# A change to a kernel

A Trainium2 kernel in Tile for eight cores. Each change is traced through the code before it is run; then its result is given, and at the end why.

## The inputs

From the reference program:

~~~python
kernel_name = 'mk_perceiver_d1_seqx_r2_522e7c'
~~~

The reference program's inputs, by name, type and shape, before any split over the cores:

~~~text
x: bfloat16 [1, 256, 512]
ctx_1024: bfloat16 [1, 25088, 512]
L0_xattn_Wq: bfloat16 [512, 512]
L0_xattn_Wk: bfloat16 [512, 512]
L0_xattn_Wv: bfloat16 [512, 512]
L0_xattn_gq: bfloat16 [32]
L0_xattn_bq: bfloat16 [32]
L0_xattn_gk: bfloat16 [32]
L0_xattn_bk: bfloat16 [32]
L0_xattn_Wp: bfloat16 [512, 512]
L0_xattn_bp: bfloat16 [512]
L0_attn_qkv_w: bfloat16 [512, 1536]
L0_attn_qkv_b: bfloat16 [1536]
L0_attn_out_w: bfloat16 [512, 512]
L0_attn_out_b: bfloat16 [512]
L0_ffn_ln_g: bfloat16 [512]
L0_ffn_ln_b: bfloat16 [512]
L0_ffn_router_w: bfloat16 [512, 8]
L0_ffn_up_W: bfloat16 [8, 512, 2048]
L0_ffn_up_b: bfloat16 [8, 2048]
L0_ffn_down_W: bfloat16 [8, 2048, 512]
L0_ffn_down_b: bfloat16 [8, 512]
L0_ffn_spec0_W: bfloat16 [2, 2048, 2048]
L0_ffn_spec0_b: bfloat16 [2, 2048]
L0_ffn_ln0_g: bfloat16 [2, 2048]
L0_ffn_ln0_b: bfloat16 [2, 2048]
L0_ffn_spec1a_W: bfloat16 [2, 2048, 1024]
L0_ffn_spec1a_b: bfloat16 [2, 1024]
L0_ffn_spec1b_W: bfloat16 [2, 1024, 2048]
L0_ffn_spec1b_b: bfloat16 [2, 2048]
L0_ffn_ln1_g: bfloat16 [2, 2048]
L0_ffn_ln1_b: bfloat16 [2, 2048]
L0_ffn_spec2_W: bfloat16 [2, 2048, 2048]
L0_ffn_spec2_b: bfloat16 [2, 2048]
~~~

## The kernel

This version passes the check below. Parts that the changes do not touch are left out, as marked.

~~~python
from contextlib import ExitStack
import ml_dtypes
import numpy as np
import concourse.bass as bass
from concourse import mybir
BF = mybir.dt.bfloat16
F32 = mybir.dt.float32
I32 = mybir.dt.int32
ACT = mybir.ActivationFunctionType
OP = mybir.AluOpType
ALL = ("core_a", "core_b", "hbm")
GRP = [list(range(8))]
AX = mybir.AxisListType.X
# ... lines 14 to 22 left out
        s[p + n] = (None, ALL)
    return s
def kernel(tc, ins, outs):
    nc = tc.nc
    V, S, P, G, D = nc.vector, nc.scalar, nc.tensor, nc.gpsimd, nc.sync
    pid = nc.sync.partition_id()
    f = lambda n: ins["L0_ffn_" + n]
    xa = lambda n: ins["L0_xattn_" + n]
    la = lambda n: ins["L0_attn_" + n]
    x, ctx, out = ins["x"], ins["ctx_1024"], outs[0]
# ... lines 33 to 45 stand in the diff
    es = ExitStack()
    with es:
        W = es.enter_context(tc.sbuf_pool(name="persist", bufs=1))
        def T(shape, dt=BF, name=None):
            return W.tile(shape, dt, name=name)
        def rsqrt(pool, xin, yout, shape, iters, tag, flat=False):
            y = pool.tile(shape, F32, name=tag + "_y", tag=tag + "_y")
            t = pool.tile(shape, F32, name=tag + "_t", tag=tag + "_t")
            fl = (lambda a: a.rearrange("p a b -> p (a b)")) if flat else (lambda a: a)
            xin, yout, y, t = fl(xin), fl(yout), fl(y[:]), fl(t[:])
            V.tensor_scalar(y.bitcast(I32), xin.bitcast(I32), -0.5, float(0x5F3759DF), OP.mult, OP.add)
            for i in range(iters):
                V.scalar_tensor_tensor(t, y, -0.5, y, OP.mult, OP.mult)
                V.tensor_mul(t, t, xin)
                V.scalar_tensor_tensor(yout if i == iters - 1 else y, t, 1.5, y, OP.add, OP.mult)
        wpT = T([128, 4, 512], name="wpT")
        warm = T([128, 512], name="warm")
        eps = T([128, 2], F32, name="eps")
        ones = T([128, 128], name="ones")
        xown = T([32, 512], name="xown")
# ... lines 66 to 81 stand in the diff
        ones5 = T([128, 128], name="ones5")
        mw = {n: T([128, 8 if n in ("up", "down") else 2, k, w], name=n) for n, k, w in
              (("up", 4, 256), ("spec1a", 16, 128), ("spec0", 16, 256), ("spec1b", 8, 256), ("spec2", 16, 256), ("down", 2, 512))}
        R = {}
        es.enter_context(tc.manual_schedule(engines={mybir.EngineType.PE, mybir.EngineType.DVE, mybir.EngineType.Pool,
                                                     mybir.EngineType.Activation, mybir.EngineType.SP}))
        st1 = ExitStack()
        A = st1.enter_context(tc.sbuf_pool(name="s1", bufs=1))
        wkv = A.tile([128, 4, 2, 512], BF, name="wkv")
        qT = [A.tile([128, 2, 256], BF, name="qT%d" % j) for j in range(2)]
        PS = st1.enter_context(tc.psum_pool(name="ps1", bufs=1))
        mtn = iter(range(1000))
        def mt(bank, dt=F32, name="mt"):
            return PS.tile([128, 512] if dt == F32 else [128, 4, 128], dt, name="%s%d" % (name, mtn.__next__()), offset=2048 * bank)
        a0 = ExitStack()
        A0 = a0.enter_context(tc.sbuf_pool(name="s0", bufs=1))
        xn_ = A0.tile([128, 2, 512], BF, name="xnat")
        wk_n = A0.tile([128, 4, 512], BF, name="wk_n")
        wq_n = A0.tile([128, 4, 512], BF, name="wq_n", tag="wq_n", bufs=1)
        gr = A0.tile([4, 4, 32], BF, name="gr")
        rows = A.tile([80, 128], BF, name="rows")
        cT = [A.tile([128, 4, 512], BF, name="cT%d" % c, tag="cT%d" % c) for c in range(6)]
        cTs = A.tile([128, 4, 128], BF, name="cTs")
        V.memset(warm[:], 0.0)
        V.memset(ones[:], 1.0)
        S.activation(dum[:], ones[0:1, 0:1], ACT.Abs_reciprocal_sqrt)
        V.memset(eps[:, 0:1], 1e-5)
        V.memset(eps[:, 1:2], 1e-10)
        def load_chunk(c):
            D.dma_start_transpose(out=cT[c][:], in_=ctx[0, 512 * c:512 * c + 512])
        D.dma_start(out=xn_[:], in_=x[0].rearrange("(t p) c -> p t c", p=128))
        S.dma_start(out=cstt[:], in_=cst_d[:])
        D.dma_start(out=wq_n[:], in_=xa("Wq").rearrange("(o p) c -> p o c", p=128))
        D.dma_start(out=wk_n[:], in_=xa("Wk").rearrange("(o p) c -> p o c", p=128))
        load_chunk(0)
        for jp in range(2):
            D.dma_start_transpose(out=wkv[:, :, jp, 256:], in_=xa("Wv")[jp * 256:jp * 256 + 256])
        load_chunk(1)
        load_chunk(2)
        for i, n in enumerate(("gq", "bq", "gk", "bk")):
            S.dma_start(out=gr[i:i + 1], in_=xa(n).rearrange("(a b d) -> a b d", a=1, b=1).to_broadcast([1, 4, 32]))
        V.memset(ones5[:], 1.0 / 512)
        G.memset(cTs[:], 0.0)
        wps = mt(7, name="wps")
        for i in range(11):
            P.matmul(wps[:], lhsT=warm[:, :128], rhs=warm[:], start=True, stop=True)
        wqT = A.tile([128, 4, 512], BF, name="wqT")
        xlT = A.tile([128, 4, 256], BF, name="xlT")
        def prep_w(nat, dst, banks, v=lambda a: a):
            for c in range(4):
                ps = mt(banks[c])
                for o in range(4):
                    P.matmul(ps[:, o * 128:o * 128 + 128], lhsT=nat[:, o, c * 128:c * 128 + 128], rhs=cent, start=True, stop=True)
                (V.tensor_copy if c % 2 else S.copy)(dst(c), v(ps[:]))
# ... lines 136 to 142 left out
        for t in range(2):
            V.tensor_scalar(xln[:, t], xn_[:, t], xmv[:, t, 0:1], None, OP.subtract)
# ... lines 145 to 198 left out
        def kv_step(u, bank=7, e=None):
# ... lines 200 to 221 left out
        fl = lambda a: a.rearrange("p a b -> p (a b)")
# ... lines 223 to 232 left out
        ps = tr4(0, 1)
# ... lines 234 to 244 left out
        ps = tr4(1, 0)
        V.tensor_scalar(khtile(0)[:], ps[:], gk, bk, OP.mult, OP.add)
        a0.close()
        A1 = st1.enter_context(tc.sbuf_pool(name="s1b", bufs=1, reuse_waits="tile"))
        sq_t, ss_t, rs_t, kr_t = {}, {}, {}, {}
        def k_sq(a, e=None):
            sq_t[a] = A1.tile([128, 2, 256], BF, name="sq%d" % a, tag="sq", bufs=2)
            (e or G.tensor_mul)(sq_t[a][:], kvt[a][:, :, :256], kvt[a][:, :, :256])
        def k_red(a):
            s_ = a // 4
            if a % 4 == 0:
                ss_t[s_] = A1.tile([128, 3, 16], F32, name="ss%d" % s_, tag="ss", bufs=2)
                if a == 48:
                    V.memset(ss_t[s_][:], 32.0)
            V.tensor_reduce(out=ss_t[s_][:, (a // 2) % 2], in_=sq_t[a][:].rearrange("p u (h d) -> p (u h) d", d=32), axis=AX, op=OP.add)
        def newton_ops(s_):
            rs_t[s_] = A1.tile([128, 3, 16], BF, name="rs%d" % s_, tag="rs", bufs=3)
            n = 3 if s_ == 3 else 2
            y = A1.tile([128, 48], F32, name="ny", tag="ny", bufs=2)
            w = A1.tile([128, 48], F32, name="nu", tag="nu", bufs=2)
            x_ = fl(ss_t[s_][:, :2])
            return [lambda: V.tensor_scalar(x_, x_, 1 / 32, 1e-5, OP.mult, OP.add)] + newton(
                fl(ss_t[s_][:, :n]), y[:, :16 * n], w[:, :16 * n], fl(rs_t[s_][:, :n]))
        def norm(src, r, name):
            kn = A1.tile([128, 2, 256], BF, name="kn" + name, tag="kn", bufs=3)
            r = r.rearrange("p (u h) -> p u h", u=2)
            for u in range(2):
                G.tensor_tensor(out=h32(kn[:, u]), in0=h32(src[:, u, :256]), in1=r[:, u].unsqueeze(2).to_broadcast([128, 8, 32]), op=OP.mult)
            kr = A1.tile([128, 4, 128], BF, name="kr" + name, tag="kr", bufs=3)
            D.dma_start_transpose(out=kr[:], in_=kn[:].rearrange("p u n -> p (u n)"))
# ... lines 275 to 277 left out
        def k_fin(a):
            V.tensor_scalar(khtile(a)[:], kr_t[a][:], gk, bk, OP.mult, OP.add)
        ats, ot = {}, {}
        xi = [0]
        def s_row(u):
            kh = kh_t[u - u % 2]
            X = []
            for _ in range(2):
                X.append(PS.tile([128, 2, 512], F32, name="sp%d" % xi[0], offset=4096 * (xi[0] % 3)))
                xi[0] += 1
            for jj in range(2):
                for g in range(4):
                    r = slice(32 * g, 32 * g + 32)
                    P.matmul(X[g // 2][:, g % 2, jj * 256:jj * 256 + 256], lhsT=kh[r, 2 * (u % 2) + jj], rhs=qT[u // 25][r, jj],
                             start=True, stop=True, tile_position=(32 * g, 0))
            at = ats[u] = A1.tile([128, 4, 512], BF, name="at%d" % u, tag="at", bufs=5)
            for i in range(2):
                S.activation(at[:, 2 * i:2 * i + 2], X[i][:], ACT.Sigmoid)
        def av(u):
# ... lines 297 to 299 left out
            vv = kvt[u - u % 2]
            for jj in range(2):
                for g in range(4):
                    P.matmul(ot[jp][32 * g:32 * g + 32, jj], lhsT=vv[:, u % 2, 256 + (4 * jj + g) * 32:256 + (4 * jj + g) * 32 + 32],
                             rhs=ats[u][:, g, jj * 256:jj * 256 + 256], start=t == 0 and jj == 0, stop=t == 24,
                             tile_position=(0, 32 * g), skip_group_check=True)
            if t == 24:
                (S.copy if jp else V.tensor_copy)(osb[:, :, 2 * jp:2 * jp + 2].rearrange("p s j q -> p j s q"), ot[jp][:].rearrange("p j (s q) -> p j s q", s=8))
        def load_rest():
# ... lines 309 to 315 stand in the diff
                            *[(k, f(k).rearrange("e (i p) -> (e i) p", p=128)) for k in
                              ("up_b", "spec0_b", "ln0_g", "ln0_b", "spec1a_b", "spec1b_b", "ln1_g", "ln1_b", "spec2_b")]):
                m = ap.shape[0]
                yield lambda n=n, m=m, ap=ap: D.dma_start(out=rows[n:n + m], in_=ap)
# ... lines 320 to 337 stand in the diff
                k = mw[n].shape[2] // h
                for e in range(2):
                    for i in range(h):
                        yield lambda n=n, e=e, i=i, k=k: D.dma_start(out=mw[n][:, e, i * k:i * k + k], in_=f(n + "_W")[e, i * k * 128:(i + 1) * k * 128].rearrange("(k p) n -> p k n", p=128))
            for e in (3, 7, 2, 0, 4, 6, 1, 5):
                yield lambda e=e: D.dma_start(out=mw["down"][:, e], in_=f("down_W")[e].rearrange("(i p) n -> p i n", p=128))
        loads, bigs = list(load_rest()), list(load_big())
        def next_load(q):
            if q:
                q.pop(0)()
        load_chunk(3)
        k_sq(4)
        qk1 = A.tile([128, 2, 256], BF, name="qk1")
        sq1 = A.tile([128, 2, 256], BF, name="sq1")
# ... lines 352 to 357 left out
        def early(h):
            m = h % 4
            if h == 0:
                ps = tr4(2, 4)
                V.tensor_scalar(khtile(2)[:], ps[:], gk, bk, OP.mult, OP.add)
                k_red(4)
            elif h == 1:
                k_sq(6, V.tensor_mul)
                k_red(6)
            elif h == 2:
# ... lines 368 to 370 left out
            elif m == 3 and h + 1 < 50:
                k_fin(h + 1)
            elif m == 0 and 8 <= h < 48:
                k_fin(h + 2)
            elif h == 5:
                k_fin(6)
        def late(h):
# ... lines 378 to 380 left out
            elif m == 2 and h + 6 < 50:
                k_red(h + 6)
            elif m == 3 and s_ <= 11:
                if h + 7 < 50:
                    k_red(h + 7)
                if h == 7:
                    V.tensor_reduce(out=ss_t[3][:, 2], in_=sq1[:].rearrange("p u (h d) -> p (u h) d", d=32), axis=AX, op=OP.add)
                    for t in range(2):
                        V.tensor_scalar(ss_t[3][:, 2, 8 * t:8 * t + 8], ss_t[3][:, 2, 8 * t:8 * t + 8], 1 / 32, xve[:, t:t + 1], OP.mult, OP.add)
                newt(s_ + 1, 0, 3)
            elif m == 0 and 4 <= h <= 44:
                newt(s_, 3, 8)
                k_norm(4 * s_)
                if 4 * s_ + 2 < 50:
                    k_norm(4 * s_ + 2)
            elif h == 5:
                G.tensor_mul(sq1[:], qk1[:], qk1[:])
            elif h == 9:
                R["q1"] = norm(qk1, rs_t[3][:, 2], "q1")
# ... lines 400 to 405 stand in the diff
                av(h - 4)
            early(h)
            u = {0: 6, 1: 8, 2: 10}.get(h, h + 9)
            if u < 50:
                kv_step(u)
            elif h == 41:
                wps = mt(7, name="wps")
            if h < 3:
                u += 1
                kv_step(u, 6, S.copy)
            if h == 3:
                ps = mt(6)
                q_mm(ps, 1)
                S.copy(qk1[:].rearrange("p t n -> p (t n)"), ps[:])
            if h and u < 50 and (u % 2 or u == 49):
                k_sq(u - 1)
            late(h)
            if h in (2, 6):
                load_chunk(4 + h // 6)
            if h == 9:
                D.dma_start_transpose(out=cTs[:, :, :64], in_=ctx[0, 3072:3136])
            if h >= 7:
                for _ in range((0, 2, 1, 1)[h % 4]):
# ... lines 429 to 451 stand in the diff
                (r,) = cc.sems
                tot = 0
                for d, s, pat in pairs:
                    kw = dict(sizes=pat[1]) if pat[1] else {}
                    kw[kind] = pat[0]
                    tot += cc.remote_dma_broadcast_einops(d, s, remote_sem=r, **kw)
                cc.wait_inc(r, tot, acquire=[d for d, _, _ in pairs])
# ... lines 459 to 468 stand in the diff
        def dummies(n, bank=7):
            ps = pt("wps", bank, (128, 512))
            for _ in range(n):
                P.matmul(ps[:, :128], lhsT=warm[:, :128], rhs=warm[:, :128], start=True, stop=True)
        bcast([(oall[:], osb[:].rearrange("p s j q -> p s (j q)"), A2A)], "rearrange")
        dummies(20)
        ps = pt("osum", 0)
        for r in range(8):
            P.matmul(ps[:].rearrange("p j q -> p (j q)"), lhsT=ident, rhs=oall[:, r], start=r == 0, stop=r == 7)
        oT = B.tile([128, 4, 32], BF, name="oT")
        V.tensor_copy(oT[:], ps[:])
        def proj(w, n, src, name, off=0, bank=2):
            ps = pt(name, bank, (128, n, 32))
            for o in range(n):
                for c in range(4):
                    P.matmul(ps[:, o], lhsT=w[:, c, off + o * 128:off + o * 128 + 128], rhs=src[:, c],
                             start=o == 0 and c == 0, stop=c == 3, skip_group_check=True)
            return ps
        def bc4(a):
# ... lines 488 to 593 stand in the diff
        S.activation(dum[:], r2[0:1, 0, 0:1], ACT.Gelu)
        nxf = B.tile([128, 4, 32], F32, name="nxf")
        V.tensor_tensor(out=nxf[:], in0=d2g[:], in1=bc4(r2[:, 0]), op=OP.mult)
        nx = C.tile([128, 4, 32], BF, name="nx")
        V.tensor_tensor(out=nx[:], in0=nxf[:], in1=cb("lnb"), op=OP.add)
        nxa = W2.tile([128, 8, 4, 32], BF, name="nxa")
        bcast([(nxa[:].rearrange("p r j q -> p r (j q)"), nx[:].rearrange("p j q -> p (j q)"), AG)], "repeat")
# ... lines 601 to 611 stand in the diff
        V.max(out=m8[:], in_=lgs[:])
        mid = C.tile([32, 1], F32, name="mid")
        V.tensor_tensor(out=mid[:], in0=m8[:, 0:1], in1=m8[:, 1:2], op=OP.add)
        wm = C.tile([32, 8], F32, name="wm")
        V.tensor_scalar(wm[:], lgs[:], m8[:, 1:2], None, OP.is_ge)
        V.tensor_scalar(mid[:], mid[:], -0.5, None, OP.mult)
        ld = C.tile([32, 8], F32, name="ld")
        S.activation(ld[:], lgs[:], ACT.Tanh, bias=mid[:])
        V.tensor_scalar(ld[:], ld[:], 0.5, 0.5, OP.mult, OP.add)
        wt = C.tile([32, 8], BF, name="wt")
        V.tensor_tensor(out=wt[:], in0=wm[:], in1=ld[:], op=OP.mult)
        wb = C.tile([128, 256], BF, name="wb")
        wB = W2.tile([128, 8, 8, 32], BF, name="wB")
        wT = W2.tile([8, 32], BF, name="wT")
        xhT = W2.tile([128, 128], F32, name="xhT")
        yall = [W2.tile([128, 8, 64], BF, name="yall%d" % h) for h in range(2)]
        fa = W2.tile([128, 8, 128], BF, name="fa")
        def spread_weights():
            ps = pt("wb", 1, (128, 8, 32))
            for e in range(8):
                P.matmul(ps[:, e], lhsT=wt[:, e:e + 1].to_broadcast([32, 128]), rhs=ident[:32, :32], start=True, stop=True,
                         skip_group_check=True)
            V.tensor_copy(wb[:], ps[:].rearrange("p e q -> p (e q)"))
            ps = pt("wtp", 0, (8, 32), BF)
            P.transpose(ps[:], wt[:], ident[:32, :32])
            V.tensor_copy(wT[:], ps[:])
        def residual():
            ps = pt("xht", 3, (128, 128))
            for c in range(4):
                P.matmul(ps[32 * c:32 * c + 32], lhsT=xh[:, c], rhs=idf[:], start=True, stop=True, tile_position=(0, 32 * c),
                         skip_group_check=True)
            V.tensor_copy(xhT[:], ps[:])
        s2.close()
        B = es.enter_context(tc.sbuf_pool(name="s3", bufs=1, reuse_waits="tile"))
        yp = [pt("yp", 4 + h, (128, 2, 256)) for h in range(2)]
        rot = {"z": [(6, 7, 2), 0], "m": [(0, 1), 0]}
        def fz(name, shape=(128, 2, 256), tag="z"):
            r = rot[tag]
            r[1] += 1
            return pt(name, r[0][r[1] % len(r[0])], shape)
# ... lines 652 to 655 left out
        dst.update({("T", e): T1[e][:] for e in T1})
# ... lines 657 to 660 left out
        cc = ces.enter_context(tc.collective(replica_groups=GRP, shared_outs=list(dst.values()), sems=len(dst)))
        sem = dict(zip(dst, cc.sems))
        def send(k, src, kw={"repeat": AG[0]}):
            inc = cc.remote_dma_broadcast_einops(dst[k], src, remote_sem=sem[k], **kw)
            cc.wait_inc(sem[k], inc, acquire=[dst[k]])
        h1, hw_ = {}, {}
        def up(e):
            ps = fz("up")
            for i in range(2):
# ... lines 670 to 676 stand in the diff
            hw_[e] = B.tile([128, 2, 256], BF, name="hw%d" % e, tag="hw", bufs=4)
            for i in range(2):
                eng.tensor_tensor(out=hw_[e][:, i].rearrange("p (r q) -> p r q", r=8), in0=h2[:, i].rearrange("p (r q) -> p r q", r=8),
                                in1=wB[:, :, e], op=OP.mult)
        ydone = [0]
        def down(e, halves=(0, 1)):
            ydone[0] += 1
            for o in [2 * h + k for h in halves for k in range(2)]:
                for i in range(2):
                    P.matmul(yp[o // 2][:, o % 2], lhsT=mw["down"][:, e, i, o * 128:o * 128 + 128], rhs=hw_[e][:, i],
                             start=ydone[0] == 1 and i == 0 and o % 2 == 0, stop=ydone[0] >= 9 and i == 1, skip_group_check=True)
        def spec(w, src, nk, mid=lambda: None):
            ps = fz("sp")
            for i in range(2):
                for k in range(nk):
                    P.matmul(ps[:, i], lhsT=w[:, k, i * 128:i * 128 + 128], rhs=src(k), start=i == 0 and k == 0, stop=k == nk - 1,
                             skip_group_check=True)
# ... lines 694 to 698 left out
        G.memset(on2[:], 1 / 2048)
        st = {p: B.tile([128, 2, 4], F32, name="st%d" % p) for p in (0, 1)}
        def z_evac(e, ps, b):
            z = zz[e] = B.tile([128, 2, 256], BF, name="zz%d" % e, tag="zz", bufs=4)
            q = B.tile([128, 2, 256], BF, name="zq%d" % e, tag="zq", bufs=2)
            for i in range(2):
                S.activation(z[:, i], ps[:, i], ACT.Identity, bias=col(*b(i)))
            V.tensor_mul(q[:], z[:], z[:])
            return z, q
        def stats(zq, p, n):
            ps = fz("st", (128, 2, 2), tag="m")
            for k in range(2):
                for t in range(2):
                    for i in range(2):
                        P.matmul(ps[:, k, t:t + 1], lhsT=zq[k][:, i, t * 128:t * 128 + 128], rhs=on2[:],
                                 start=t == 0 and k == 0 and i == 0, stop=i == 1, skip_group_check=True)
            S.copy(st[p][:, n], ps[:].rearrange("p k t -> p (k t)"))
        def ln_coef(p):
# ... lines 717 to 723 left out
            v2 = lambda a: a.rearrange("p (n t) -> p n t", n=2)
            f8 = ab[:].rearrange("p k n -> p (k n)")
            ops = [lambda: V.tensor_reduce(out=r[:], in_=SA[p][:].rearrange("p r k -> p k r"), axis=AX, op=OP.add),
                   lambda: V.tensor_mul(v2(vr[:]), m, m),
                   lambda: V.tensor_tensor(out=v2(vr[:]), in0=q, in1=v2(vr[:]), op=OP.subtract),
                   lambda: V.tensor_scalar(vr[:], vr[:], 0.0, 1e-5, OP.max, OP.add)]
            ops += newton(vr[:], y[:], u[:], ab[:, 0])
            ops += [lambda: V.tensor_mul(v2(ab[:, 1]), m, v2(ab[:, 0])),
                    lambda: V.tensor_copy(hl[:, 0], f8),
                    lambda: V.tensor_tensor(out=hl[:, 1], in0=f8, in1=hl[:, 0], op=OP.subtract)]
            return hl, ops
        def ln_bcast(hl, n):
            ps = fz("lb", (128, 2, 2, 128), tag="m")
            for k in range(2):
                for t in range(2):
                    for v in range(2):
                        i = k * 4 + n * 2 + t
                        P.matmul(ps[:, k, t], lhsT=hl[:, v, i:i + 1].to_broadcast([128, 128]), rhs=ident,
                                 start=k == 0 and t == 0 and v == 0, stop=v == 1, skip_group_check=True)
            return ps
        def ln_apply(e, ps, ops=()):
            zh = B.tile([128, 2, 256], BF, name="zh%d" % e, tag="zh", bufs=2)
            tm = B.tile([128, 2, 256], F32, name="tm%d" % e, tag="tm", bufs=2)
            bb = lambda k: ps[:, k].rearrange("p t q -> p (t q)")
            ops = list(ops)
            for k in range(4):
                i = k % 2
                if k < 2:
                    V.tensor_tensor(out=tm[:, i], in0=zz[e][:, i], in1=bb(0), op=OP.mult)
                else:
                    V.tensor_tensor(out=zh[:, i], in0=tm[:, i], in1=bb(1), op=OP.subtract)
# ... lines 755 to 757 left out
        def h2_tile(e):
            return B.tile([128, 2, 256], BF, name="h2_%d" % e, tag="h2", bufs=3)
# ... lines 760 to 762 left out
        def s1a(n, e):
            ps = fz("s1a", (128, 256))
            for k in range(16):
                P.matmul(ps[:], lhsT=mw["spec1a"][:, n, k], rhs=Hs[e][:, k // 2, k % 2], start=k == 0, stop=k == 15)
            t1[e] = B.tile([128, 256], BF, name="t1_%d" % e)
            S.activation(t1[e][:], ps[:], ACT.Gelu, bias=col("spec1a_b", n))
            send(("T", e), t1[e][:])
        def act2(e, ps, b, g=None, eng=V):
            h = h2_tile(e)
            for i in range(2):
                S.activation(h[:, i], ps[:, i], ACT.Gelu, bias=col(*b(i)), scale=col(*g(i)) if g else 1.0)
            weigh(e, h, eng)
        up(1)
        send(("H", 1), fl3(h1[1]))
        spread_weights()
        up(5)
        send(("H", 5), fl3(h1[5]))
        up(0)
        send("w", wb[:])
# ... lines 782 to 793 stand in the diff
        s1a(1, 5)
        send(("H", 6), fl3(h1[6]))
        down(3)
        down(7)
        z0 = z_evac(0, spec(mw["spec0"][:, 0], H_(0), 16), lambda i: ("spec0_b", i))
        p4_ = spec(mw["spec0"][:, 1], H_(4), 16, lambda: stats(z0, 0, 0))
        z4 = z_evac(4, p4_, lambda i: ("spec0_b", 2 + i))
        p1_ = spec(mw["spec1b"][:, 0], lambda k: T1[1][:, k], 8)
        stats(z4, 0, 1)
        send(("S", 0), st[0][:].rearrange("p n k -> p (n k)"))
# ... lines 804 to 811 left out
        def mid5():
            stats(z5, 1, 1)
            send(("S", 1), st[1][:].rearrange("p n k -> p (n k)"))
        p2_ = spec(mw["spec2"][:, 0], H_(2), 16, mid5)
        act2(2, p2_, lambda i: ("spec2_b", i), eng=G)
        lb = {0: ln_bcast(hl0, 0), 4: ln_bcast(hl0, 1)}
        p6_ = spec(mw["spec2"][:, 1], H_(6), 16)
        for n, e in enumerate((0, 4)):
# ... lines 820 to 825 left out
        for n, e in enumerate((1, 5)):
            zh = ln_apply(e, lb[e])
            h = h2_tile(e)
            for i in range(2):
                S.activation(h[:, i], zh[:, i], ACT.Identity, scale=col("ln1_g", 2 * n + i), bias=col("ln1_b", 2 * n + i))
            weigh(e, h)
        pys = fz("ysum", (128, 128), tag="m")
        for o in range(4):
            P.matmul(pys[32 * o:32 * o + 32], lhsT=wT[:], rhs=dnb[:, o * 128:o * 128 + 128], start=True, stop=False,
                     tile_position=(0, 32 * o), skip_group_check=True)
        ysb = [B.tile([128, 2, 256], BF, name="ysb%d" % h, tag="zq", bufs=2) for h in range(2)]
        down(1)
        ydone[0] = 8
        for h in range(2):
            down(5, (h,))
            S.copy(ysb[h][:].rearrange("p a b -> p (a b)").rearrange("p (s j q) -> p j s q", s=8, j=2), yp[h][:].rearrange("p j (s q) -> p j s q", s=8))
            send(("y", h), ysb[h][:].rearrange("p a b -> p (a b)").rearrange("p (s f) -> p s f", s=8), {"rearrange": A2A[0]})
        dummies(12, 3)
        for h in range(2):
            for r in range(8):
                for o in (2 * h, 2 * h + 1):
                    P.matmul(pys[32 * o:32 * o + 32], lhsT=yall[h][:, r, (o % 2) * 32:(o % 2) * 32 + 32], rhs=ident, start=False, stop=r == 7,
                             tile_position=(0, 32 * o), skip_group_check=True)
        fo = B.tile([128, 128], BF, name="fo")
        V.tensor_tensor(out=fo[:], in0=pys[:], in1=xhT[:], op=OP.add)
# ... lines 851 to 853 left out
        for o in range(4):
            (D if o % 2 else S).dma_start(out=od[o], in_=fa[32 * o:32 * o + 32])
~~~

## The check

Each version is built for the chip and then run in the instruction-level simulator with its race detector on. The run must end, and the outputs must be finite and agree with the reference within bounds. A version can fail by a data race, a semaphore race, a deadlock, NaN or inf, wrong values, a read of memory that it has not written, or a refusal by the build. The simulator fills memory that was never written with NaN and refuses most reads of bytes that still belong to an earlier tile. Tile gives a tile its slot at its first write; tiles of one tag take their slots in the order in which the code first writes them, while other ready work may be reordered; a deadlock over slots is found when the kernel is built. The race detector takes semaphore waits and drains, with what follows from them, as order. Queue order serves between TensorE's matmuls and transposes, except in the row-tile case below; on another engine it does not order a compute instruction's write after an earlier compute instruction's read, whatever the distance. It also counts as data races, when nothing orders them, two engines on one PSUM bank and 32-partition quadrant, reads included; two matmuls from different row tiles of one tiling mode into one bank and quadrant; and two Pool instructions in which different Q7 cores both read or both write the same 16 partitions, the cores being counted from each operand's start partition. A wait on an engine's compute instruction covers its earlier compute instructions. Most reads of SBUF or PSUM bytes last written under another tensor's name are refused, padding included.

## Change 1, to the kernel above

~~~diff
--- before.py
+++ after.py
@@ -33,13 +33,9 @@
     cen = np.zeros((128, 128), np.float32)
     for g in range(4):
         cen[32 * g:32 * g + 32, 32 * g:32 * g + 32] = np.eye(32) - 1 / 32
-    msk = np.zeros((8, 128, 2, 32), np.float32)
-    for c in range(8):
-        for r in range(8):
-            for h in range(2):
-                for p in range(16):
-                    msk[c, r * 16 + p, h] = (r * 32 + h * 16 + p) <= (c * 32 + np.arange(32))
-    cst = np.concatenate([np.eye(128, dtype=np.float32), cen], 1).astype(ml_dtypes.bfloat16)
+    tri = np.tile((np.arange(32)[:, None] <= np.arange(32)[None, :]).astype(np.float32), (4, 1))
+    msk = np.broadcast_to((np.arange(8)[None, :] < np.arange(8)[:, None]).astype(np.float32)[:, None, :], (8, 128, 8)).copy()
+    cst = np.concatenate([np.eye(128, dtype=np.float32), cen, tri], 1).astype(ml_dtypes.bfloat16)
     cst_d = nc.inline_tensor(cst, name="cst_c")
     msk_d = nc.inline_tensor(msk.astype(ml_dtypes.bfloat16), name="msk_c")
     idf_d = nc.inline_tensor(np.eye(128, dtype=np.float32), name="idf_c")
@@ -66,16 +62,14 @@
         xTp = T([128, 4, 32], F32, name="xTp")
         cols = T([128, 80], F32, name="cols")
         dum = T([1, 1], F32, name="dum")
-        cstt = T([128, 256], name="cstt")
-        ident, cent = cstt[:, :128], cstt[:, 128:]
+        cstt = T([128, 288], name="cstt")
+        ident, cent, trit = cstt[:, :128], cstt[:, 128:256], cstt[:, 256:]
         gcol = T([128, 4], F32, name="gcol")
         gqs = T([128, 2], F32, name="gqs")
         qkvw = T([128, 4, 1536], name="qkvw")
         outw = T([128, 4, 512], name="outw")
         rw = T([128, 4, 8], name="rw")
-        dnb = T([8, 512], name="dnb")
-        vb = T([1, 512], name="vb")
-        mask = T([128, 2, 32], name="mask")
+        mask = T([128, 8], name="mask")
         idf = T([128, 128], F32, name="idf")
         osb = T([128, 8, 4, 32], name="osb")
         oall = T([128, 8, 128], name="oall")
@@ -309,7 +303,6 @@
             n = 0
             yield lambda: D.dma_start(out=xown[:], in_=x[0, bass.ds(pid * 32, 32), :])
             for key, ap in (("bp", xa("bp").rearrange("(a p) -> a p", p=128)),
-                            ("qkb", la("qkv_b")[0:1024].rearrange("(a p) -> a p", p=128)),
                             ("ob", la("out_b").rearrange("(a p) -> a p", p=128)),
                             ("lng", f("ln_g").rearrange("(a p) -> a p", p=128)),
                             ("lnb", f("ln_b").rearrange("(a p) -> a p", p=128)),
@@ -320,18 +313,16 @@
                 R[key] = n
                 n += m
             R["n"] = n
-            yield lambda: D.dma_start(out=vb[:], in_=la("qkv_b")[1024:1536].rearrange("(a c) -> a c", a=1))
-            yield lambda: D.dma_start(out=mask[:], in_=msk_d[bass.ds(pid, 1)].rearrange("a p h q -> (a p) h q"))
+            yield lambda: D.dma_start(out=mask[:], in_=msk_d[bass.ds(pid, 1)].rearrange("a p r -> (a p) r"))
             yield lambda: D.dma_start(out=idf[:], in_=idf_d[:])
             yield lambda: D.dma_start(out=rw[:], in_=f("router_w").rearrange("(c p) e -> p c e", p=128))
-            yield lambda: D.dma_start(out=dnb[:], in_=f("down_b")[:])
         def load_big():
             for h in range(2):
                 yield lambda h=h: D.dma_start_transpose(out=wpT[:, :, 256 * h:256 * h + 256], in_=xa("Wp")[256 * h:256 * h + 256])
             for h in range(4):
                 yield lambda h=h: D.dma_start(out=qkvw[:, h], in_=la("qkv_w")[128 * h:128 * h + 128])
-            for h in range(2):
-                yield lambda h=h: D.dma_start(out=outw[:, 2 * h:2 * h + 2], in_=la("out_w")[256 * h:256 * h + 256].rearrange("(c p) n -> p c n", p=128))
+            for j in range(4):
+                yield lambda j=j: D.dma_start(out=outw[32 * j:32 * j + 32], in_=la("out_w")[128 * j:128 * j + 128].rearrange("(g d) n -> d g n", g=4))
             for e in (1, 5, 0, 4, 2, 6, 3, 7):
                 yield lambda e=e: D.dma_start(out=mw["up"][:, e], in_=f("up_W")[e].rearrange("(c p) n -> p c n", p=128))
             for n, h in (("spec1a", 2), ("spec0", 4), ("spec1b", 2), ("spec2", 4)):
@@ -400,6 +391,43 @@
             elif h == 13:
                 V.tensor_scalar(qT[1][:].rearrange("p j (t q) -> p t j q", t=2), R["q1"][:].rearrange("p (t j) q -> p t j q", t=2),
                                 gqs[:, 0:1], gqs[:, 1:2], OP.mult, OP.add)
+        rsum = W.tile([128, 2, 4], F32, name="rsum")
+        rmean = W.tile([128, 2, 4], BF, name="rmean")
+        xTc = W.tile([128, 4, 32], F32, name="xTc")
+        obc = W.tile([128, 4], F32, name="obc")
+        mx = W.tile([128, 32], F32, name="mx")
+        def centre_weights(k, w):
+            for c in range(4):
+                yield lambda c=c: V.tensor_reduce(out=rsum[:, k, c:c + 1], in_=w[:, c], axis=AX, op=OP.add)
+            yield lambda: V.tensor_scalar(rsum[:, k], rsum[:, k], 1 / 512, None, OP.mult)
+            yield lambda: V.tensor_copy(rmean[:, k], rsum[:, k])
+            for c in range(4):
+                yield lambda c=c: V.tensor_scalar(w[:, c], w[:, c], rsum[:, k, c:c + 1], None, OP.subtract)
+        def col(k, i=0, m=1):
+            return cols[:, R[k] + i:R[k] + i + m]
+        def own_tokens():
+            n = R["n"]
+            ps = mt(7, BF, "rowps")
+            P.transpose(ps[:, 0, :n], rows[:n], ident[:n, :n])
+            V.tensor_copy(cols[:, :n], ps[:, 0, :n])
+            ps = mt(7, BF, "xops")
+            for c in range(4):
+                P.transpose(ps[:, c, :32], xown[:, c * 128:c * 128 + 128], ident[:32, :32])
+            V.tensor_tensor(out=xTp[:], in0=ps[:, :, :32], in1=col("bp", 0, 4).unsqueeze(2).to_broadcast([128, 4, 32]), op=OP.add)
+            xb = A.tile([128, 5, 32], BF, name="xb")
+            V.tensor_copy(xb[:, :4], xTp[:])
+            V.tensor_copy(xb[:, 4, :4], col("ob", 0, 4))
+            ps = mt(7, F32, "xmean")
+            for c in range(4):
+                P.matmul(ps[:, :32], lhsT=ones5[:], rhs=xb[:, c], start=c == 0, stop=c == 3)
+            for c in range(4):
+                P.matmul(ps[:, 32:33], lhsT=ones5[:], rhs=xb[:, 4, c:c + 1], start=False, stop=c == 3, skip_group_check=True)
+            mo = A.tile([128, 1], F32, name="mo")
+            V.tensor_copy(mo[:], ps[:, 32:33])
+            V.tensor_tensor(out=xTc[:], in0=xTp[:], in1=ps[:, :32].unsqueeze(1).to_broadcast([128, 4, 32]), op=OP.subtract)
+            V.tensor_scalar(mx[:], ps[:, :32], mo[:], None, OP.add)
+            V.tensor_scalar(obc[:], col("ob", 0, 4), mo[:], None, OP.subtract)
+        prep = [o for k, w in enumerate((wpT, outw)) for o in centre_weights(k, w)]
         for h in range(50):
             s_row(h)
             if h >= 4:
@@ -429,23 +457,19 @@
                     next_load(bigs)
                     next_load(loads)
             if h > 41:
+                if h == 43:
+                    own_tokens()
+                    wps = mt(7, name="wps")
+                elif h > 43:
+                    for _ in range(4):
+                        if prep:
+                            prep.pop(0)()
                 for _ in range(3):
                     P.matmul(wps[:], lhsT=warm[:, :128], rhs=warm[:], start=True, stop=True)
         while bigs:
             next_load(bigs)
         for u in (46, 47, 48, 49):
             av(u)
-        n = R["n"]
-        ps = mt(7, BF, "rowps")
-        P.transpose(ps[:, 0, :n], rows[:n], ident[:n, :n])
-        V.tensor_copy(cols[:, :n], ps[:, 0, :n])
-        ps = mt(5, BF, "xops")
-        for c in range(4):
-            P.transpose(ps[:, c, :32], xown[:, c * 128:c * 128 + 128], ident[:32, :32])
-        V.tensor_tensor(out=xTp[:], in0=ps[:, :, :32], in1=cols[:, R["bp"]:R["bp"] + 4].unsqueeze(2).to_broadcast([128, 4, 32]), op=OP.add)
-        def col(k, i=0, m=1):
-            return cols[:, R[k] + i:R[k] + i + m]
-        S.activation(dum[:], osb[0:1, 0, 3, 0:1], ACT.Abs_reciprocal_sqrt)
         st1.close()
         def bcast(pairs, kind):
             with tc.collective(replica_groups=GRP, shared_outs=[d for d, _, _ in pairs], sems=1) as cc:
@@ -459,10 +483,14 @@
         AG = ("R p f -> S p R f", None)
         A2A = ("R p S f -> S p R f", None)
         W2 = es.enter_context(tc.sbuf_pool(name="late", bufs=1, reuse_waits="tile"))
+        dnb = W2.tile([8, 512], BF, name="dnb")
+        D.dma_start(out=dnb[:], in_=f("down_b")[:])
         PX = es.enter_context(tc.psum_pool(name="ps2", bufs=1, reuse_waits="tile"))
         C = es.enter_context(tc.sbuf_pool(name="s2r", bufs=1, reuse_waits="tile"))
         s2 = ExitStack()
         B = s2.enter_context(tc.sbuf_pool(name="s2", bufs=1, reuse_waits="tile"))
+        qb = B.tile([1, 1536], BF, name="qb")
+        D.dma_start(out=qb[:], in_=la("qkv_b").rearrange("(a c) -> a c", a=1))
         pn = iter(range(1000))
         def pt(name, bank, shape=(128, 4, 32), dt=F32):
             return PX.tile(list(shape), dt, name="%s_%d" % (name, next(pn)), offset=2048 * bank)
@@ -488,106 +516,129 @@
             return a.unsqueeze(1).to_broadcast([128, 4, 32])
         def cb(k, i=0, m=4):
             return col(k, i, m).unsqueeze(2).to_broadcast([128, m, 32])
-        def centre(xb, xf, name):
-            ps = pt(name + "m", 0, (128, 32))
-            for c in range(4):
-                P.matmul(ps[:], lhsT=ones5[:], rhs=xb[:, c], start=c == 0, stop=c == 3)
-            dummies(10)
-            d = C.tile([128, 4, 32], F32, name=name + "d")
-            V.tensor_tensor(out=d[:], in0=xf[:], in1=bc4(ps[:]), op=OP.subtract)
+        def variance(d, name):
             q = B.tile([128, 4, 32], BF, name=name + "q")
             V.tensor_mul(q[:], d[:], d[:])
             ps = pt(name + "v", 1, (128, 32))
             for c in range(4):
                 P.matmul(ps[:], lhsT=ones5[:], rhs=q[:, c], start=c == 0, stop=c == 3)
-            return d, ps
+            return ps
+        def mean_of(k, src):
+            ps = pt("pm", 0, (128, 32))
+            for c in range(4):
+                P.matmul(ps[:], lhsT=rmean[:, k, c:c + 1].to_broadcast([128, 128]), rhs=src[:, c], start=c == 0, stop=c == 3)
+            return ps
         ps = proj(wpT, 4, oT, "wp")
-        x1b = B.tile([128, 4, 32], BF, name="x1b")
-        x1 = B.tile([128, 4, 32], F32, name="x1")
-        V.tensor_tensor(out=x1b[:], in0=ps[:], in1=xTp[:], op=OP.add)
-        V.tensor_tensor(out=x1[:], in0=ps[:], in1=xTp[:], op=OP.add)
-        d1, v1 = centre(x1b, x1, "l1")
-        dummies(10)
+        S.activation(dum[:], oT[0:1, 0, 0:1], ACT.Abs_reciprocal_sqrt)
+        pm1 = mean_of(0, oT)
+        dummies(6)
+        d1 = B.tile([128, 4, 32], F32, name="d1")
+        V.tensor_tensor(out=d1[:], in0=ps[:], in1=xTc[:], op=OP.add)
+        v1 = variance(d1, "l1")
+        dummies(4)
         r1 = B.tile([128, 32], F32, name="r1")
         S.activation(r1[:], v1[:], ACT.Abs_reciprocal_sqrt, bias=eps[:, 0:1])
         S.activation(dum[:], r1[0:1, 0:1], ACT.Exp)
+        mt1 = C.tile([128, 32], F32, name="mt1")
+        V.tensor_tensor(out=mt1[:], in0=pm1[:], in1=mx[:], op=OP.add)
+        pk = [pt("pk", b, (128, 128)) for b in (2, 0)]
+        pv, pq = pt("pv", 3, (128, 128)), pt("pq", 1)
+        def tok_bias(ps, off):
+            for j in range(4):
+                P.matmul(ps[32 * j:32 * j + 32], lhsT=ones[:1, :32], rhs=qb[:, off + j * 128:off + j * 128 + 128], start=True, stop=False,
+                         tile_position=(0, 32 * j), skip_group_check=True)
+        def tok_proj(ps, off):
+            for c in range(4):
+                for j in range(4):
+                    P.matmul(ps[32 * j:32 * j + 32], lhsT=xl[:, c], rhs=qkvw[:, c, off + j * 128:off + j * 128 + 128], start=False, stop=c == 3,
+                             tile_position=(0, 32 * j), skip_group_check=True)
+        def feat_proj(ps, off):
+            for j in range(4):
+                P.matmul(ps[:, j], lhsT=qb[:, off + j * 128:off + j * 128 + 128], rhs=ones[:1, :32], start=j == 0, stop=False, skip_group_check=True)
+            for j in range(4):
+                for c in range(4):
+                    P.matmul(ps[:, j], lhsT=qkvw[:, c, off + j * 128:off + j * 128 + 128], rhs=xl[:, c], start=False, stop=c == 3, skip_group_check=True)
+        for ps, off in ((pk[0], 512), (pk[1], 512), (pv, 1024)):
+            tok_bias(ps, off)
+        dummies(4)
         xl = B.tile([128, 4, 32], BF, name="xl")
         V.tensor_tensor(out=xl[:], in0=d1[:], in1=bc4(r1[:]), op=OP.mult)
-        x1o = B.tile([128, 4, 32], F32, name="x1o")
-        G.tensor_tensor(out=x1o[:], in0=x1[:], in1=cb("ob"), op=OP.add)
-        def elu1(off, name, bank):
-            ps = proj(qkvw, 4, xl, name, off, bank)
-            z = B.tile([128, 4, 32], F32, name="z" + name)
-            V.tensor_tensor(out=z[:], in0=ps[:], in1=cb("qkb", off // 128), op=OP.add)
-            zn = B.tile([128, 4, 32], F32, name="zn" + name)
-            V.tensor_scalar(zn[:], z[:], 0.0, None, OP.min)
-            ze = B.tile([128, 4, 32], F32, name="ze" + name)
-            S.activation(ze[:], zn[:], ACT.Exp)
-            o = B.tile([128, 4, 32], BF, name="e" + name)
-            fl = lambda a: a[:].rearrange("p a b -> p (a b)")
-            V.scalar_tensor_tensor(fl(o), fl(z), 0.0, fl(ze), OP.max, OP.add)
-            return o
+        d1o = C.tile([128, 4, 32], F32, name="d1o")
+        G.tensor_tensor(out=d1o[:], in0=d1[:], in1=obc[:].unsqueeze(2).to_broadcast([128, 4, 32]), op=OP.add)
         va = B.tile([128, 4, 33], BF, name="va")
         G.memset(va[:, :, 32:], 1.0)
-        kp = elu1(512, "k", 2)
-        vps = pt("vps", 3, (128, 128))
-        for c in range(4):
+        def elu1(pe, pr, name):
+            f = (lambda a: a) if len(pe.shape) == 2 else (lambda a: a.rearrange("p a b -> p (a b)"))
+            ze = B.tile([128, 128], F32, name="ze" + name)
+            zr = B.tile([128, 128], F32, name="zr" + name)
+            o = B.tile([128, 128], BF, name="e" + name)
+            S.activation(ze[:], f(pe[:]), ACT.Exp)
+            V.tensor_scalar(zr[:], f(pr[:]), 0.0, None, OP.max)
+            V.scalar_tensor_tensor(o[:], ze[:], 1.0, zr[:], OP.min, OP.add)
+            return o
+        tok_proj(pk[0], 512)
+        tok_proj(pk[1], 512)
+        kt = elu1(pk[0], pk[1], "k")
+        tok_proj(pv, 1024)
+        S.copy(va[:, :, :32], pv[:].rearrange("p (g d) -> p g d", d=32))
+        feat_proj(pq, 0)
+        qp = elu1(pq, pq, "q")
+        sp = pt("st", 4, (128, 4, 512))
+        for i in range(4):
             for j in range(4):
-                P.matmul(vps[32 * j:32 * j + 32], lhsT=xl[:, c], rhs=qkvw[:, c, 1024 + j * 128:1152 + j * 128], start=c == 0, stop=False,
-                         tile_position=(0, 32 * j), skip_group_check=True)
-        for j in range(4):
-            P.matmul(vps[32 * j:32 * j + 32], lhsT=ones[:1, :32], rhs=vb[:, j * 128:j * 128 + 128], start=False, stop=True,
-                     tile_position=(0, 32 * j), skip_group_check=True)
-        S.copy(va[:, :, :32], vps[:].rearrange("p (g d) -> p g d", d=32))
-        kall = B.tile([128, 8, 4, 32], BF, name="kall")
-        vaug = B.tile([128, 8, 4, 33], BF, name="vaug")
-        bcast([(kall[:].rearrange("p r j q -> p r (j q)"), kp[:].rearrange("p j q -> p (j q)"), AG),
-               (vaug[:].rearrange("p h a b -> p h (a b)"), va[:].rearrange("p a b -> p (a b)"),
-                ("R (j h p) f -> S (R p) (j h) f", {"j": 4, "h": 2}))], "repeat")
-        qp = elu1(0, "q", 1)
-        S.activation(dum[:], qp[0:1, 0, 0:1], ACT.Abs_reciprocal_sqrt)
-        dummies(24)
-        kst = B.tile([128, 4, 2, 8, 16], BF, name="kst")
-        for j in range(4):
-            V.tensor_copy(kst[:, j].rearrange("p h r k -> p r h k"), kall[:, :, j].rearrange("p r (h k) -> p r h k", h=2))
-        sc = [pt("sc%d" % g, 4 + g, (128, 4, 2, 32)) for g in range(4)]
-        scs = [B.tile([128, 4, 2, 32], BF, name="scs%d" % g) for g in range(4)]
-        scr = [B.tile([128, 4, 2, 32], BF, name="scr%d" % g) for g in range(2)]
-        av_ = pt("av", 3, (128, 4, 33))
-        for j in range(4):
-            for h in range(2):
+                g = (i + j) % 4
+                P.matmul(sp[32 * g:32 * g + 32, j, :33], lhsT=kt[32 * j:32 * j + 32, 32 * g:32 * g + 32], rhs=va[32 * j:32 * j + 32, g],
+                         start=True, stop=True, tile_position=(32 * j, 32 * g), skip_group_check=True)
+        ks = B.tile([128, 4, 33], BF, name="ks")
+        V.tensor_copy(ks[:], sp[:, :, :33])
+        kva = B.tile([128, 8, 4, 33], BF, name="kva")
+        bcast([(kva[:].rearrange("p r j f -> p r (j f)"), ks[:].rearrange("p j f -> p (j f)"), AG)], "repeat")
+        pkf = pt("pkf", 2)
+        feat_proj(pkf, 512)
+        kf = elu1(pkf, pkf, "kf")
+        S.activation(dum[:], kf[0:1, 0:1], ACT.Abs_reciprocal_sqrt)
+        qm = B.tile([128, 8, 128], BF, name="qm")
+        for r in range(0, 8, 4):
+            V.tensor_tensor(out=qm[:, r:r + 4], in0=qp[:].unsqueeze(1).to_broadcast([128, 4, 128]),
+                            in1=mask[:, r:r + 4].unsqueeze(2).to_broadcast([128, 4, 128]), op=OP.mult)
+        dg = pt("dg", 4, (128, 4, 512))
+        for i in range(4):
+            for g in range(4):
+                j = (i + g) % 4
+                P.matmul(dg[32 * j:32 * j + 32, g, :32], lhsT=kf[32 * g:32 * g + 32, 32 * j:32 * j + 32], rhs=qp[32 * g:32 * g + 32, 32 * j:32 * j + 32],
+                         start=True, stop=True, tile_position=(32 * g, 32 * j), skip_group_check=True)
+        scs = B.tile([128, 4, 32], BF, name="scs")
+        V.tensor_tensor(out=scs[:], in0=dg[:, :, :32], in1=trit.unsqueeze(1).to_broadcast([128, 4, 32]), op=OP.mult)
+        dummies(16, 3)
+        av_ = pt("av", 4, (128, 4, 512))
+        for i in range(4):
+            for j in range(4):
+                g = (i + j) % 4
+                P.matmul(av_[32 * j:32 * j + 32, g, :33], lhsT=scs[32 * j:32 * j + 32, g], rhs=va[32 * j:32 * j + 32, g],
+                         start=True, stop=False, tile_position=(32 * j, 32 * j), skip_group_check=True)
+        for r in range(8):
+            for i in range(4):
                 for g in range(4):
-                    P.matmul(sc[g][:, j, h], lhsT=kst[32 * g:32 * g + 32, j, h].rearrange("p r k -> p (r k)"),
-                             rhs=qp[32 * g:32 * g + 32, j], start=True, stop=True, tile_position=(32 * g, 0), skip_group_check=True)
-        mb = mask[:].unsqueeze(1).to_broadcast([128, 4, 2, 32])
-        S.copy(scr[0][:], sc[2][:])
-        S.copy(scr[1][:], sc[3][:])
-        V.tensor_tensor(out=scs[0][:], in0=sc[0][:], in1=mb, op=OP.mult)
-        V.tensor_tensor(out=scs[1][:], in0=sc[1][:], in1=mb, op=OP.mult)
-        V.tensor_tensor(out=scs[2][:], in0=scr[0][:], in1=mb, op=OP.mult)
-        V.tensor_tensor(out=scs[3][:], in0=scr[1][:], in1=mb, op=OP.mult)
-        for g in range(4):
-            for j in range(4):
-                for h in range(2):
-                    P.matmul(av_[32 * g:32 * g + 32, j], lhsT=scs[g][:, j, h], rhs=vaug[:, 2 * j + h, g],
-                             start=j == 0 and h == 0, stop=h == 1, tile_position=(0, 32 * g), skip_group_check=True)
-        dummies(20)
+                    j = (i + g) % 4
+                    P.matmul(av_[32 * j:32 * j + 32, g, :33], lhsT=qm[32 * g:32 * g + 32, r, 32 * j:32 * j + 32], rhs=kva[32 * g:32 * g + 32, r, j],
+                             start=False, stop=r == 7, tile_position=(32 * g, 32 * j), skip_group_check=True)
+        dummies(8, 3)
         nr = B.tile([128, 4, 1], F32, name="nr")
-        V.tensor_scalar(nr[:], av_[:, :, 32:], 1e-6, None, OP.add)
+        V.tensor_scalar(nr[:], av_[:, :, 32:33], 1e-6, None, OP.add)
         V.reciprocal(nr[:], nr[:])
         ao = B.tile([128, 4, 32], BF, name="ao")
         V.tensor_tensor(out=ao[:], in0=av_[:, :, :32], in1=nr[:].to_broadcast([128, 4, 32]), op=OP.mult)
         aT = B.tile([128, 4, 32], BF, name="aT")
         V.transpose(aT[:].rearrange("p j q -> p (j q)"), ao[:].rearrange("p j q -> p (j q)"))
         ps = proj(outw, 4, aT, "ow")
-        x2b = B.tile([128, 4, 32], BF, name="x2b")
-        x2 = C.tile([128, 4, 32], F32, name="x2")
-        V.tensor_tensor(out=x2b[:], in0=ps[:], in1=x1o[:], op=OP.add)
-        V.tensor_tensor(out=x2[:], in0=ps[:], in1=x1o[:], op=OP.add)
-        d2, v2 = centre(x2b, x2, "l2")
+        pm2 = mean_of(1, aT)
+        dummies(6, 3)
+        d2 = C.tile([128, 4, 32], F32, name="d2")
+        V.tensor_tensor(out=d2[:], in0=ps[:], in1=d1o[:], op=OP.add)
+        v2 = variance(d2, "l2")
         d2g = B.tile([128, 4, 32], F32, name="d2g")
         V.tensor_tensor(out=d2g[:], in0=d2[:], in1=cb("lng"), op=OP.mult)
-        dummies(14)
+        dummies(10, 3)
         r2 = C.tile([128, 2, 32], F32, name="r2")
         S.activation(r2[:, 0], v2[:], ACT.Abs_reciprocal_sqrt, bias=eps[:, 1:2], scale=1 + 1e-5)
         S.activation(r2[:, 1], v2[:], ACT.Abs_reciprocal_sqrt, bias=eps[:, 0:1])
@@ -601,11 +652,13 @@
         hid = C.tile([128, 4, 32], F32, name="hid")
         xh = C.tile([128, 4, 32], F32, name="xh")
         G.tensor_tensor(out=hid[:], in0=d2[:], in1=bc4(r2[:, 1]), op=OP.mult)
-        G.tensor_tensor(out=xh[:], in0=x2[:], in1=hid[:], op=OP.add)
+        V.tensor_tensor(out=mt1[:], in0=mt1[:], in1=pm2[:], op=OP.add)
+        G.tensor_tensor(out=xh[:], in0=d2[:], in1=hid[:], op=OP.add)
+        G.tensor_tensor(out=xh[:], in0=xh[:], in1=bc4(mt1[:]), op=OP.add)
         lg = pt("lg", 0, (32, 8))
         for c in range(4):
             P.matmul(lg[:], lhsT=nx[:, c], rhs=rw[:, c], start=c == 0, stop=c == 3)
-        dummies(20)
+        dummies(16, 3)
         lgs = C.tile([32, 8], F32, name="lgs")
         V.tensor_copy(lgs[:], lg[:])
         m8 = C.tile([32, 8], F32, name="m8")
@@ -670,7 +723,7 @@
                 for c in range(4):
                     P.matmul(ps[:, i], lhsT=mw["up"][:, e, c, i * 128:i * 128 + 128], rhs=nxa[:, :, c, :],
                              start=i == 0 and c == 0, stop=c == 3, skip_group_check=True)
-            h1[e] = B.tile([128, 2, 256], BF, name="h1_%d" % e, tag="h1", bufs=4)
+            h1[e] = B.tile([128, 2, 256], BF, name="h1_%d" % e, **(dict(tag="h2", bufs=3) if e in (3, 7) else dict(tag="h1", bufs=4)))
             for i in range(2):
                 S.activation(h1[e][:, i], ps[:, i], ACT.Gelu, bias=col("up_b", 2 * e + i))
         def weigh(e, h2, eng=V):
@@ -782,12 +835,12 @@
         send(("H", 0), fl3(h1[0]))
         up(4)
         send(("H", 4), fl3(h1[4]))
-        up(2)
-        up(6)
         up(3)
         weigh(3, h1[3], G)
         up(7)
         weigh(7, h1[7], G)
+        up(2)
+        up(6)
         residual()
         s1a(0, 1)
         send(("H", 2), fl3(h1[2]))
~~~

### Trace

1. The hunks in order.
- Constants: `msk` becomes [8,128,8], and `tri` is appended to `cst`.
- Persist pool: `cstt` is 288 wide; `vb` and `dnb` leave; `mask` is [128,8].
- `load_rest`: the `qkb` rows, `vb` and `dnb` loads go. `load_big`: `outw` becomes four loads of 32 partitions.
- New `rsum`, `rmean`, `xTc`, `obc`, `mx`, `centre_weights` and `own_tokens` (bank 7), run at h==43; `prep` is popped from h=44.
- The block after the loop goes. `dnb` moves to `W2` and `qb` is new in `B`.
- Attention is rewritten: `pk` banks 2 and 0, `pv` 3, `pq` 1, and `st`, `dg`, `av` each on banks 4 to 7; one collective carries `kva`.
- `xh` is rebuilt from `d2` and `mt1`. `h1` of experts 3 and 7 takes tag `h2`; `up(2)`, `up(6)` come later.

2. Constants. `tri[k,q]` is k<=q, tiled four times over the partitions; `msk[c,p,r]` is r<c. `trit` is columns 256 to 287 of 288. The mask load gives [128,8]. Shapes agree, and the diagonal block (r==c) is left to `trit`.

3. `outw`: `outw[32*j:32*j+32]` is [32,4,512] and the source, "(g d) n -> d g n", is [32,4,512]. Channel 128j+32g+d lands at partition 32j+d, chunk g. `V.transpose` of `ao[32j+q, g, d]` gives `aT[32j+d, g, q]`. These match.

4. Are the inputs of `own_tokens` there at h==43? `R["n"]` is set when `list(load_rest())` runs. The loads number about 18 and pop from h=7 at roughly one a step, well before 43; part of that loop header is left out. In `xmean`, the c=0 matmul has `start=True` and clears the bank; column 32 then starts with `start=False` onto clear bits, so its first matmul overwrites and the next three add. Only `xb[:, 4, :4]` of the last row is read, and it is written. Each vector instruction has at most one PSUM tensor input. Closed.

5. Does `prep` run out before `st1.close()`? Each weight yields 4+1+1+4=10 operations, 20 in all. Steps h=44 to 49 pop 4 each, 24. The first two bigs are `wpT` and bigs 7 to 10 are `outw`, issued long before. `rmean` is copied after the scaling by 1/512. Complete.

6. Persist space falls: `vb` and `dnb` give 2 KiB, against about 770 bytes added. `qb` adds 3 KiB to `B`, from which `kall`, `vaug`, `kst` and others leave. No total can be formed.

7. K and V bias matmuls. `tok_bias` has `start=True` once per quadrant j, K=1; `tok_proj` follows with `start=False`, K=128, at position (0,32j). Is that two row tiles of one mode? One has 32 rows and the other 128, so the tiling modes differ. `feat_proj` clears with j=0 only; j=1 to 3 write clear columns. The bank reuses (2 after `wp`, 0 after `pm1`, 1 after `v1`) each follow the printed reader `d1`, `mt1`, `r1`.

8. `elu1`: min(exp z,1)+max(z,0) equals elu+1. For `kt`, ScalarE reads bank 2 and VectorE bank 0; for Q both read bank 1, which Tile serializes as same-bank accesses of one tensor. Shapes are [128,128]. Fine.

9. The row tiles of `st`. `sp[32*g:..., j, :33]` is 512 fp32 per j, so j is bank 4+j; the position is (32j,32g). Bank 4+j is written only from row tile j. i=0 has g=j; i=3, j=3 has g=2. Closed by the index j on both sides.

10. `dg`: out `dg[32*j.., g]`, position (32g,32j): bank 4+g only from row tile g. Closed likewise. `scs` on VectorE reads all of `dg` before `av_` is written, which also orders the `dg` matmuls ahead.

11. `av_`, first loop: out `av_[32*j:32*j+32, g, :33]`, `tile_position=(32 * j, 32 * j)`. At i=0, g=j. At i=1, j=0: g=1, so row tile 0 writes bank 5, quadrant 0. At i=3, j=3: g=2, so row tile 3 writes bank 6, quadrant 3. The operands do sit at partitions 32j, so the row tile is j.

12. `av_`, second loop: the same output slice, `tile_position=(32 * g, 32 * j)`. At r=0, i=0: g=j. At r=0, i=3, g=1: j=0, so row tile 1 adds into bank 5, quadrant 0. Step 11 wrote that bank and quadrant from row tile 0. Both have K=32, M=32, hence one tiling mode. The same holds for all 12 pairs with g not equal to j, at r=0 through r=7.

13. Does anything order the two loops? No instruction stands between them. The second loop's operands are `qm`, made on VectorE before `dg`, and `kva`, whose arrival follows from `ks` on the eight cores, copied before the first loop. Neither wait depends on a first-loop matmul having finished. The reader `nr` comes after both. `dummies(16, 3)` stands before the first loop and `dummies(8, 3)` after the second. Queue order alone remains, and it does not serve across row tiles. The Trainium skill's PSUM page says that different row tiles may not access one bank at once and that software must synchronise them. Tile gives two TensorE instructions on one tile queue order only, so no semaphore comes from there. This one stays open: a PSUM conflict.

14. Values beyond it: `start=True` comes once per bank and quadrant in the first loop, so the sums would be right. `mt1` gains `pm2` before `lg` takes bank 0, by the printed order and the reuse wait. `xh` is d2+mean+hid, the former x2+hid.

15. Slots: tag `h1` takes 1,5,0,4,2,6 over four; expert 2 waits for the send of 1, issued earlier. Tag `h2` takes 3,7, then the `h2_tile` users, over three; the readers of 3 and 7 are the `weigh` calls on Pool, already issued. No cycle is seen.

16. Weighing. Build, space and slots show no refusal or cycle, and the arithmetic holds. The one fault is in step 13: matmuls of row tiles j and g into one bank and quadrant of `av_`, unordered on every schedule. The forecast is a data race reported at the second `av_` loop.

Verdict before the run: it fails with a data race (chance of passing: 12 in 100).

### Result

The version failed with a data race.

~~~text
concourse.bass_interp.WorkerRaceCondition: Worker process crashed during simulation: 1 (exit code 1), 2 (exit code 1), 4 (exit code 1), 6 (exit code 1), 7 (exit code 1), 8 (exit code 1)
Worker 1 raised bass_rust.PsumBankConflict: PSUM bank conflict (core 0): PE WRITE(av_16_3110) and the earlier PE WRITE(av_16_3110) both use PSUM bank 4, partitions 32-63, and nothing orders them: the earlier instruction is PE instruction #3834 and engine PE is only synchronized with PE instructions through #3774. PSUM collision: two Tensor Engine matmuls from different row tiles (stationary operands at SBUF partitions 32 and 0, tiling mode 32x32) write the same PSUM bank quadrant (partitions 32-63 and 32-63) without ordering. The PE array runs different row tiles of one tiling mode concurrentl [cut]
Prior Instruction I-3124 :  PE Matmult out=[dt.float32@av_16_3110_set+65536:[[2048, 32], [1, 33]]] in=[dt.bfloat16@va_2936_set+4224:[[132, 32], [1, 33]], dt.bfloat16@scs_3091_set+4096:[[128, 32], [1, 32]]] start_tensor_calc=True stop_tensor_calc=False tile_size=(32, 32) tile_position=(32, 32) ldweights=False  layer=timed_kernel
Current Instruction I-3131 :  PE Matmult out=[dt.float32@av_16_3110_set+65536:[[2048, 32], [1, 33]]] in=[dt.bfloat16@kva_3038_set+33:[[1056, 32], [1, 33]], dt.bfloat16@qm_3071_set+32:[[1024, 32], [1, 32]]] start_tensor_calc=False stop_tensor_calc=False tile_size=(32, 32) tile_position=(0, 32) ldweights=False  layer=timed_kernel
Prior Instruction Traceback:
File "kernel.py", line 617, in kernel
P.matmul(av_[32 * j:32 * j + 32, g, :33], lhsT=scs[32 * j:32 * j + 32, g], rhs=va[32 * j:32 * j + 32, g],
~~~

## Trying a fix

Steps 11 to 13 found this: in av_16_3110, I-3124 at (32, 32) is the first loop with j=1, g=0, and I-3131 at (0, 32) the second, both in bank 4, partitions 32-63. The diagonal term needs its own bank, since va fixes its row tile at j.

~~~diff
--- before.py
+++ after.py
@@ -611,10 +611,13 @@
         V.tensor_tensor(out=scs[:], in0=dg[:, :, :32], in1=trit.unsqueeze(1).to_broadcast([128, 4, 32]), op=OP.mult)
         dummies(16, 3)
-        av_ = pt("av", 4, (128, 4, 512))
+        ad = pt("ad", 0, (128, 4, 33))
         for i in range(4):
             for j in range(4):
                 g = (i + j) % 4
-                P.matmul(av_[32 * j:32 * j + 32, g, :33], lhsT=scs[32 * j:32 * j + 32, g], rhs=va[32 * j:32 * j + 32, g],
-                         start=True, stop=False, tile_position=(32 * j, 32 * j), skip_group_check=True)
+                P.matmul(ad[32 * j:32 * j + 32, g], lhsT=scs[32 * j:32 * j + 32, g], rhs=va[32 * j:32 * j + 32, g],
+                         start=True, stop=True, tile_position=(32 * j, 32 * j), skip_group_check=True)
+        ads = B.tile([128, 4, 33], F32, name="ads")
+        S.copy(ads[:], ad[:])
+        av_ = pt("av", 4, (128, 4, 512))
         for r in range(8):
             for i in range(4):
@@ -622,11 +625,12 @@
                     j = (i + g) % 4
                     P.matmul(av_[32 * j:32 * j + 32, g, :33], lhsT=qm[32 * g:32 * g + 32, r, 32 * j:32 * j + 32], rhs=kva[32 * g:32 * g + 32, r, j],
-                             start=False, stop=r == 7, tile_position=(32 * g, 32 * j), skip_group_check=True)
+                             start=r == 0, stop=r == 7, tile_position=(32 * g, 32 * j), skip_group_check=True)
         dummies(8, 3)
         nr = B.tile([128, 4, 1], F32, name="nr")
-        V.tensor_scalar(nr[:], av_[:, :, 32:33], 1e-6, None, OP.add)
+        V.tensor_tensor(out=ads[:], in0=av_[:, :, :33], in1=ads[:], op=OP.add)
+        V.tensor_scalar(nr[:], ads[:, :, 32:33], 1e-6, None, OP.add)
         V.reciprocal(nr[:], nr[:])
         ao = B.tile([128, 4, 32], BF, name="ao")
-        V.tensor_tensor(out=ao[:], in0=av_[:, :, :32], in1=nr[:].to_broadcast([128, 4, 32]), op=OP.mult)
+        V.tensor_tensor(out=ao[:], in0=ads[:, :, :32], in1=nr[:].to_broadcast([128, 4, 32]), op=OP.mult)
         aT = B.tile([128, 4, 32], BF, name="aT")
         V.transpose(aT[:].rearrange("p j q -> p (j q)"), ao[:].rearrange("p j q -> p (j q)"))
~~~

In bank 0, quadrant j of ad is written from row tile j alone; in av_, bank 4+g is written from row tile g alone. Bank 0 was last read for kt, and pm2 takes it after ads is copied. VectorE adds one PSUM and one SBUF input. The new risks are 528 bytes per partition in B and a later fault in the reordered experts that the first race hid. Both look modest. Chance of passing: 77 in 100.

The patched version passed the check.

The pass confirms the placement, the space and the order of events. The patched version was not run on a chip. The patch cures the fault. It gives up accumulating the diagonal inside `av_`, for a ScalarE copy and a VectorE add. "Needs its own bank" is too strong: a VectorE read of `av_` between the loops, waited for by the second, would also order them. No other printed place shows the slip.

## Why change 1 failed

The rule is on the Trainium skill's PSUM page: different row tiles may not access one bank at once, and software must synchronise them. Before the change `av_` had one row tile, by `tile_position=(0, 32 * g)`, and each `sc[g]` had its own bank.

The page measured error 1004 at four or more fp32 columns per matmul; here there are 33. A run of the failing version on the chip can therefore end with that error when the matmuls overlap (not run here).

The trace in hindsight. The forecast was right, and by the true cause. Steps 11 to 13 decided it. Step 12's example pair, "row tile 1 adds into bank 5, quadrant 0", also conflicts; the pair reported is in bank 4, quadrant 1.

Step 4 is false in "part of that loop header is left out": `for _ in range((0, 2, 1, 1)[h % 4]):` is printed directly before the `next_load` lines. By that header the 17 loads (`xown`, 13 row loads, `mask`, `idf`, `rw`) end at h=23, well before 43, so the step's conclusion holds.

Step 6 formed no space total; the failing version built, which settles that, and the patched version still fits with `ads` added.

To carry over. When tiled matmuls of one tiling mode write one PSUM bank and quadrant, in one loop or in several, compare their row tiles. If they differ, queue order between TensorE instructions does not serve: a wait or an explicit drain must stand between them, or they need different banks or quadrants.
